# A change to a kernel

A Trainium2 kernel in raw Bass. Each change is traced through the code before it is run; then its result is given, and at the end why.

## The inputs

The reference program's inputs, by name, type and shape:

~~~text
L0_attn_x: float32 [8, 1024, 128]
L0_attn_ln_w: float32 [128]
L0_attn_ln_b: float32 [128]
L0_attn_in_proj_w: float32 [128, 800]
L0_attn_conv_w: float32 [512, 4]
L0_attn_conv_b: float32 [512]
L0_attn_dt_bias: float32 [32]
L0_attn_A_log: float32 [32]
L0_attn_D_skip: float32 [32]
L0_attn_rms_w: float32 [256]
L0_attn_out_proj_w: float32 [256, 128]
L0_attn_mlp_w1: float32 [128, 512]
L0_attn_mlp_b1: float32 [512]
L0_attn_mlp_w2: float32 [512, 128]
L0_attn_mlp_b2: float32 [128]
L0_ffn_Wr: float32 [128, 8]
L0_ffn_br: float32 [8]
L0_ffn_W1: float32 [8, 128, 512]
L0_ffn_b1: float32 [8, 512]
L0_ffn_W2: float32 [8, 512, 128]
L0_ffn_b2: float32 [8, 128]
~~~

## The kernel

This version passes the check below. Parts that the changes do not touch are left out, as marked.

~~~python
from contextlib import ExitStack
import concourse.bass as bass
from concourse import mybir
F32 = mybir.dt.float32
BF16 = mybir.dt.bfloat16
I32 = mybir.dt.int32
U32 = mybir.dt.uint32
ALU = mybir.AluOpType
ACT = mybir.ActivationFunctionType
AX = mybir.AxisListType
P = 128
SEQS, LEN, D = 8, 1024, 128
# ... lines 13 to 15 left out
HEADS, HD, INNER, STATE = 32, 8, 256, 128
TAPS = 4
HALO = TAPS - 1
XBLK = HALO + P
CONV = INNER + 2 * STATE
# ... lines 21 to 35 left out
def need(eng, sem, t, back=0):
    value = t + 1 - back
    if not isinstance(value, int) or value > 0:
        eng.wait_ge(sem, value)
carrier = [None]
def need_apart(eng, sem, t, back=0):
    need(eng, sem, t, back)
# ... lines 43 to 60 left out
def build(nc, x, ln_w, ln_b, in_proj_w, conv_w, conv_b, dt_bias, A_log, D_skip, rms_w, out_proj_w,
# ... lines 62 to 65 left out
    with ExitStack() as ctx:
        ctx.enter_context(nc.allow_non_contiguous_dma(reason="columns of a few hundred biases, one element a partition"))
        def sb(name, shape, dt=F32):
            return ctx.enter_context(nc.sbuf_tensor(name, shape, dt))
        stage_sems = []
        carrier[0] = nc.alloc_semaphore(name="carrier")
        def sem(name):
            s = nc.alloc_semaphore(name=name)
            stage_sems.append(s)
            return s
# ... lines 76 to 85 left out
        zrow = sb("zrow", [P, 8 * D])
        filled = nc.alloc_semaphore(name="filled")
        spilled = nc.alloc_semaphore(name="spilled")
        lnw = sb("lnw", [P, 1])
        lnb = sb("lnb", [P, 1])
        b1_col = sb("b1_col", [P, NF])
        brow = sb("brow", [P, EXPERTS])
        b2row = sb("b2row", [P, D])
        dskip = sb("dskip", [P, HEADS])
        w_in = sb("w_in", [P, CONV])
        tap_w = sb("tap_w", [P, 4, TAPS])
        tap_b = sb("tap_b", [P, 4])
        w_z = sb("w_z", [P, INNER])
        w_dt = sb("w_dt", [P, HEADS])
        w_out = sb("w_out", [P, 2, D])
        w_m1 = sb("w_m1", [P, FF])
        w_m2 = sb("w_m2", [P, NF, D])
        w_r = sb("w_r", [P, EXPERTS])
        mean = sb("mean", [P, TILES])
        rstd = sb("rstd", [P, TILES])
        ssq = sb("ssq", [P, TILES])
        token_of, choice_of = (sb(n, [P, COLS], U32) for n in ("token_of", "choice_of"))
        is_other, is_first = (sb(n, [P, COLS]) for n in ("is_other", "is_first"))
        logits = sb("logits", [P, TILES, EXPERTS])
        arena = sb("arena", [P, 72 * XBLK])
        xT = arena[:, :].rearrange("p (t c) -> p t c", c=XBLK)
        x1 = arena[:, 0:TILES * D].rearrange("p (t d) -> p t d", d=D)
        arena2 = sb("arena2", [P, TILES * ROWLEN])
        dec = arena2[:, 0:4 * TILES * HEADS].rearrange("p (f t h) -> p f t h", f=4, h=HEADS)
        pre, post, gapA, gapB = (dec[:, f] for f in range(4))
        rows = arena2[:, :].rearrange("p (t c) -> p t c", c=ROWLEN)
        arena3 = sb("arena3", [P, TILES * D])
        proj = arena3[:, :].rearrange("p (t d) -> p t d", d=D)
# ... lines 119 to 124 stand in the diff
        minus_m, mr = sb("minus_m", [P, TILES]), sb("mean_rstd", [P, TILES])
        with ExitStack() as st:
            st.callback(stage_over)
            def sbt(name, shape, dt=F32):
                return st.enter_context(nc.sbuf_tensor(name, shape, dt))
            def pst(name, shape):
                return st.enter_context(nc.psum_tensor(name, shape, F32))
            ONACT = 2
# ... lines 133 to 139 stand in the diff
            hc = sbt("n_hc", [P, SEQS - ONACT, D])
            stats = sbt("n_stats", [P, TILES, 6])
            sd2, scale2, sd1, shift2 = (sbt("n_" + n, [P, TILES]) for n in ("sd2", "scale2", "sd1", "shift2"))
# ... lines 143 to 148 left out
            alog, expa, aneg = (sbt("n_" + n, [P, HEADS]) for n in ("alog", "expa", "aneg"))
            pT = [pst(f"n_pT{k}", [P, 2, 512]) for k in range(2)]
            pR, pX = pst("n_pR", [P, 512]), pst("n_pX", [P, 512])
            pE = [pst(f"n_pE{k}", [P, 512]) for k in range(2)]
            pC = [pE[0][:, :], pE[1][:, :], pT[0][:, 0, :], pT[0][:, 1, :]]
            pG = [[pT[1][:, 0, :], pT[1][:, 1, :], pR[:, :], pX[:, :]], pC]
            s_x = [sem(f"n_x{g}") for g in range(STEPS)]
            (loaded, s_first, s_zrow, s_mask, s_ident, s_ones, s_masks, s_eps, s_stat, s_agg, s_root, s_sc, s_sh, s_hna, s_hc, s_hnp,
             s_turn, s_aff, s_halo, s_raw, s_raws, s_back, s_rawr, s_min, s_exp, s_ln, s_a, s_neg, s_dt, s_da, s_pc, s_post, s_pre,
             s_pg, s_gap, s_fin, s_all, s_fold) = (
                 sem("n_" + n) for n in (
# ... lines 160 to 166 stand in the diff
            def flat(f, q):
                return f[:, QT * q:QT * (q + 1), :].rearrange("p t h -> p (t h)")
            def flat_all(f):
                return f.rearrange("p t h -> p (t h)")
            @block.sync
# ... lines 172 to 182 stand in the diff
                         (brow[:, :], br.partition_broadcast(P)),
                         (b2row[:, :], mlp_b2.partition_broadcast(P)),
                         (w_m1[:, :], mlp_w1),
                         (w_m2[:, :, :], mlp_w2.rearrange("(c p) d -> p c d", p=P)),
                         (w_r[:, :], Wr)]
                assert len(loads) == LOADS
                for dst, src in loads:
                    sp.dma_start(dst, src).then_inc(loaded, 16)
                zeros = choice.rearrange("(n p r) d -> n p (r d)", p=P, r=8)
                sp.wait_ge(s_zrow, 1)
                for n in range(2 * TOKENS // (8 * P)):
                    sp.dma_start(zeros[n], zrow[:, :]).then_inc(filled, 16)
                sp.wait_ge(loaded, 16 * LOADS)
                need(sp, s_dt, QUARTERS - 1)
                sp.dma_start(decays[0], flat_all(dt)).then_inc(spilled, 16)
                need(sp, s_da, QUARTERS - 1)
                sp.dma_start(decays[1], flat_all(da)).then_inc(spilled, 16)
            @block.gpsimd
            def _(g_):
# ... lines 202 to 209 left out
                g_.memset(xT[:, 0:SEQS, 0:HALO], 0.0).then_inc(s_halo, 1)
# ... lines 211 to 229 left out
                def apply(g):
                    t = slice(SEQS * g + ONACT, SEQS * (g + 1))
                    wide = [P, SEQS - ONACT, D]
# ... lines 233 to 238 left out
                    g_.tensor_tensor(hn[:, g % 2, ONACT:SEQS, :], hc[:, :, :], scale2[:, t].unsqueeze(2).broadcast_to(wide),
                                     ALU.mult).then_inc(s_hnp, 1)
                def halo(g):
                    need(g_, s_aff, g)
                    g_.tensor_copy(xT[:, group(g + 1), 0:HALO], xT[:, group(g), P:XBLK]).then_inc(s_halo, 1)
# ... lines 244 to 254 left out
            def _(pe):
                def idle(count):
                    for _ in range(count):
                        pe.matmul(pE[1][:, :], ones[:, :], zrow[:, 0:512], start=True, stop=True)
                def turn(g):
                    need(pe, s_hna, g)
                    need(pe, s_hnp, g)
                    need(pe, s_aff, g, 2)
# ... lines 263 to 268 stand in the diff
                    for c in range(4):
                        t = QT * q + 4 * c
                        i = pe.matmul(pR[HEADS * c:HEADS * (c + 1), :], w_dt[:, :], xT[:, t:t + 4, HALO:XBLK], start=True, stop=True)
                    i.then_inc(s_raw, 1)
                def back(q):
                    need(pe, s_raws, q)
                    need(pe, s_rawr, q, 1)
                    by_tile = pX[:, :].rearrange("p (c j h) -> p j c h", c=4, h=HEADS)
                    for j in range(4):
                        i = pe.transpose(by_tile[:, j], raws[:, q % 2, P * j:P * (j + 1)], ident[:, :])
# ... lines 279 to 284 stand in the diff
                def gaps(h):
                    c0, c1, c2 = 2 * QC * h, 2 * QC * h + QC, 2 * QC * h + 2 * QC
                    da_all = flat_all(da)
# ... lines 288 to 294 left out
                    rows_of(3, c1 - QC // 2, c2 - QC // 2, 3, 0, True).then_inc(s_pg, 1)
                    pe.wait_ge(s_pg, 2 * h + 1)
# ... lines 297 to 303 left out
                    i.then_inc(s_pg, 1)
                pe.wait_ge(s_ones, 1)
                pe.wait_ge(s_zrow, 1)
                idle(WARM)
# ... lines 308 to 313 stand in the diff
                    if g >= 3 and g % 2:
                        back(g // 2 - 1)
                raw(QUARTERS - 1)
                back(QUARTERS - 1)
# ... lines 318 to 327 left out
            def _(a):
                first = [(lnw[:, :], ln_w.rearrange("(p a) -> p a", a=1)),
                         (lnb[:, :], ln_b.rearrange("(p a) -> p a", a=1)),
                         (w_dt[:, :], in_proj_w[:, INNER + CONV:INNER + CONV + HEADS]),
                         (dtb[:, :], dt_bias.partition_broadcast(P)),
                         (alog[:, :], A_log.partition_broadcast(P))]
                assert len(first) == FIRST
                for dst, src in first:
                    a.dma_start(dst, src).then_inc(s_first, 16)
                a.wait_ge(s_eps, 2)
                a.activation(warm[:, :], eps[:, :], ACT.Sqrt, bias=eps2[:, 0:1])
                def root(g):
                    need(a, s_agg, g)
                    a.activation(sd2[:, group(g)], mv[:, group(g), 1], ACT.Sqrt, bias=eps2[:, 0:1], scale=1.0 + EPS).then_inc(s_root, 1)
                def apply(g):
                    need(a, s_sh, g)
                    need(a, s_turn, g, 2)
                    for b in range(ONACT):
                        t = SEQS * g + b
                        i = a.activation(hn[:, g % 2, b, :], xall[:, t, :], ACT.Identity, bias=shift2[:, t:t + 1], scale=scale2[:, t:t + 1])
                    i.then_inc(s_hna, 1)
                def affine(g):
                    need(a, s_turn, g)
                    for h in range(2):
                        t = SEQS * g + 4 * h
# ... lines 353 to 358 stand in the diff
                    a.activation(raws[:, q % 2, :], pR[:, :], ACT.Copy).then_inc(s_raws, 1)
                def exp(q):
                    need(a, s_min, q)
                    a.activation(flat(work, q), flat(work, q), ACT.Exp).then_inc(s_exp, 1)
                def ln(q):
                    need(a, s_exp, q)
                    a.activation(flat(work, q), flat(work, q), ACT.Ln, bias=1.0).then_inc(s_ln, 1)
                def powers(q):
                    need(a, s_pc, q)
                    a.activation(flat(pre, q), pC[q], ACT.Exp, scale=-1.0).then_inc(s_pre, 1)
# ... lines 369 to 374 stand in the diff
                        a.wait_ge(s_first, 16 * FIRST)
                    if g >= 2:
                        affine(g - 2)
# ... lines 378 to 382 left out
                a.activation(sd1[:, :], mv[:, :, 1], ACT.Sqrt, bias=eps[:, 0:1]).then_inc(s_root, 1)
# ... lines 384 to 394 left out
                for h in range(2):
                    a.wait_ge(s_pg, 2 * h + 2)
                    for dst, q, bank in ((gapA, 2 * h, 0), (gapB, 2 * h, 1), (gapB, 2 * h + 1, 2), (gapA, 2 * h + 1, 3)):
                        a.activation(flat(dst, q), pG[h][bank], ACT.Exp).then_inc(s_gap, 1)
            @block.vector
            def _(v):
                def statistics(g):
                    v.wait_ge(s_x[g], 16)
                    for b in range(SEQS):
                        i = v.bn_stats(stats[:, SEQS * g + b, :], xall[:, SEQS * g + b, :])
                    i.then_inc(s_stat, 1)
                def moments(g):
                    need(v, s_stat, g)
                    for b in range(SEQS):
                        i = v.bn_aggr(mv[:, SEQS * g + b, :], stats[:, SEQS * g + b, :])
# ... lines 410 to 421 left out
                                    dtb[:, :].unsqueeze(1).broadcast_to([P, QT, HEADS]), ALU.add).then_inc(s_rawr, 1)
                def lesser(q):
# ... lines 424 to 429 stand in the diff
                                           op0=ALU.max, op1=ALU.add).then_inc(s_dt, 1)
                    need(v, s_dt, q)
# ... lines 432 to 436 left out
                for g in range(STEPS):
# ... lines 438 to 443 left out
                    if g == 6:
                        v.wait_ge(s_first, 16 * FIRST)
# ... lines 446 to 448 left out
                invert(STEPS - 1)
                shift(STEPS - 1)
# ... lines 451 to 456 stand in the diff
                v.tensor_scalar(aneg[:, :], expa[:, :], -1.0, None, ALU.mult).then_inc(s_neg, 1)
                biased(2)
                lesser(2)
# ... lines 460 to 465 stand in the diff
                for q in range(QUARTERS):
# ... lines 467 to 472 stand in the diff
            PAIRS = TILES // G2
            W = G2 * P
            WI = G2 * INNER
            BACK = SEQS // G2
            def sbt(name, shape, dt=F32):
# ... lines 478 to 484 stand in the diff
            bt = sbt("s_bt", [P, 2, W])
# ... lines 486 to 492 stand in the diff
            y2 = sbt("s_y2", [P, WI])
            zs = sbt("s_zs", [P, 2, WI])
            yg = sbt("s_yg", [P, 2, WI])
            sq = sbt("s_sq", [P, G2, INNER])
# ... lines 497 to 500 left out
            inverse = sbt("s_inverse", [P, 1])
            farthest = sbt("s_farthest", [P, 1])
# ... lines 503 to 511 stand in the diff
            s_far, s_ext, s_inv, s_all, s_row = (sem("s_" + n) for n in ("far", "ext", "inv", "all", "row"))
            s_xf, s_mr, s_mm = (sem("s_" + n) for n in ("xfirst", "mr", "mm"))
            block = st.enter_context(nc.Block())
# ... lines 515 to 523 left out
            def columns(m):
                return pU[m % 2][:, 0:G2 * XBLK].rearrange("p (t c) -> p t c", c=XBLK)
            def by_tile(ap):
                return ap.rearrange("p (t c) -> p t c", t=G2)
            def mine(p):
                q = G2 * (p % BACK)
                return state[:, q:q + G2, :].rearrange("p t c -> p (t c)")
            @block.sync
            def _(sp):
                sp.dma_start(x_first[:, :, :], x.rearrange("b (s p) d -> s p b d", p=P)[0]).then_inc(s_xf, 16)
            @block.gpsimd
            def _(g):
                def carry_a(p):
                    need(g, s_py, p, 3)
                    need(g, s_ua, p, 3)
                    need(g, s_st, p, BACK)
                    g.tensor_tensor(heads(sa[:, p % 3, :]), heads(mine(p)), spread(gapA, p), ALU.mult).then_inc(s_sa, 1)
                def scale(p):
                    need(g, s_xt, p)
                    need(g, s_py, p, 3)
                    g.tensor_tensor(heads(xa[:, p % 3, :]), heads(xt[:, p % 2, :]), spread(pre, p), ALU.mult).then_inc(s_xa, 1)
                def skip(p):
                    need(g, s_y2, p, 4)
                    g.tensor_tensor(dx[:, p % 4, :].rearrange("p (t h c) -> p t h c", t=G2, c=HD),
                                    xt[:, p % 2, :].rearrange("p (t h c) -> p t h c", t=G2, c=HD),
                                    dskip[:, :].unsqueeze(1).unsqueeze(3).broadcast_to([P, G2, HEADS, HD]), ALU.mult).then_inc(s_dx, 1)
                def gated(p):
                    need(g, s_y1, p)
                    need(g, s_dx, p)
                    need(g, s_yg, p, 1)
                    g.tensor_tensor(y2[:, :], y1[:, p % 2, :], dx[:, p % 4, :], ALU.add).then_inc(s_y2, 1)
                    need(g, s_y2, p)
                    need(g, s_zs, p)
                    need(g, s_sq, G2 * p + 1, 2 * G2)
                    need(g, s_pyt, p, 2)
                    g.tensor_tensor(yg[:, p % 2, :], y2[:, :], zs[:, p % 2, :], ALU.mult).then_inc(s_yg, 1)
# ... lines 560 to 589 stand in the diff
                def gram(p):
                    need(pe, s_bs, p)
                    need(pe, s_cs, p)
                    need(pe, s_zs, p, 2)
                    for t in range(G2):
                        r = slice(P * t, P * (t + 1))
                        i = pe.matmul(pG[:, r], bs[:, p % 2, r], cs[:, p % 3, r], start=True, stop=True)
                    i.then_inc(s_pg, 1)
                def project_z(p):
                    need(pe, s_gm, p + 1 if p + 1 < PAIRS else p)
                    for t in range(G2):
                        i = pe.matmul(pG[:, INNER * t:INNER * (t + 1)], xT[:, G2 * p + t, HALO:XBLK], w_z[:, :], start=True, stop=True)
                    i.then_inc(s_pz, 1)
                def states(p):
                    need(pe, s_bt, p)
                    need(pe, s_xa, p)
                    need(pe, s_st, p, 1)
                    for t in range(G2):
                        for c in range(2):
                            r = slice(CHUNK * c, CHUNK * (c + 1))
                            i = pe.matmul(pS[c][:, INNER * t:INNER * (t + 1)], bt[r, p % 2, P * t:P * (t + 1)],
                                          xa[r, p % 3, INNER * t:INNER * (t + 1)], start=True, stop=True)
                    i.then_inc(s_ps, 1)
                def outputs(p):
                    need(pe, s_gm, p)
                    need(pe, s_y1, p, 1)
                    for t in range(G2):
                        n = slice(INNER * t, INNER * (t + 1))
                        pe.matmul(pY[:, n], gm[:, p % 3, P * t:P * (t + 1)], xa[:, p % 3, n], start=(t == 0), stop=False,
                                  skip_group_check=True)
                    need(pe, s_sa, p)
                    need(pe, s_sb, p)
                    for t in range(G2):
                        n = slice(INNER * t, INNER * (t + 1))
                        for c, carried in enumerate((sa[:, p % 3, n], sB[:, p % 2, n])):
                            r = slice(CHUNK * c, CHUNK * (c + 1))
                            i = pe.matmul(pY[r, n], cs[:, p % 3, P * t + CHUNK * c:P * t + CHUNK * (c + 1)], carried, start=False, stop=True,
                                          skip_group_check=True)
                    i.then_inc(s_py, 1)
# ... lines 629 to 634 left out
                def out_project(p):
                    need(pe, s_yt, p)
                    for t in range(G2):
                        for c in range(2):
                            r = INNER * t + P * c
# ... lines 640 to 644 left out
                need(pe, s_bt, PAIRS - 1)
                pe.transpose(pTr[0:1, 0:P], farther[:, :], ident[:, :]).then_inc(s_row, 1)
            @block.scalar
# ... lines 648 to 653 stand in the diff
                            need(a, s_ptb, p, 2)
# ... lines 655 to 670 stand in the diff
                    need(a, s_ptx, p)
                    need(a, s_xa, p, 2)
                    need(a, s_dx, p, 2)
                    a.activation(xt[:, p % 2, :], pTr[:, 0:WI], ACT.Silu).then_inc(s_xt, 1)
                def silu_bt(p):
                    need(a, s_ptb, p)
                    need(a, s_ps, p, 2)
                    a.activation(bt[:, p % 2, :], pTr[:, 0:W], ACT.Silu).then_inc(s_bt, 1)
# ... lines 679 to 686 left out
                def squares(p):
                    for t in range(G2):
                        need(a, s_sq, G2 * p + t, G2)
                        a.activation(sq[:, t, :], yg[:, p % 2, INNER * t:INNER * (t + 1)], ACT.Square,
                                     accum_out=ssq[:, G2 * p + t:G2 * p + t + 1]).then_inc(s_sq, 1)
                def projected(p):
# ... lines 693 to 695 left out
                    a.activation(proj[:, G2 * p:G2 * (p + 1), :].rearrange("p t d -> p (t d)"), pO[:, 0:W], ACT.Copy).then_inc(s_o, 1)
                def residual_first(p):
# ... lines 698 to 703 left out
                    for i in range(2):
                        t = 2 * q + i
                        a.activation(res[:, q, i, :], x_first[:, t, :], ACT.Identity, bias=minus_m[:, t:t + 1], scale=rstd[:, t:t + 1])
                staged([(0, first_tap(0)), (0, first_tap(1)), (1, silu_b), (1, silu_c), (5, projected), (1, silu_x), (0, first_tap(2)),
                        (0, first_tap(3)), (1, silu_bt), (4, turned), (4, squares), (2, silu_z), (2, residual_first)])
            @block.vector
# ... lines 710 to 718 stand in the diff
                    return stage
                def mask(p):
                    need(v, s_pg, p)
                    need(v, s_py, p, 3)
                    v.tensor_tensor(by_tile(gm[:, p % 3, :]), by_tile(pG[:, 0:W]), causal[:, :].unsqueeze(1).broadcast_to([P, G2, P]),
                                    ALU.mult).then_inc(s_gm, 1)
                def add_a(p):
                    need(v, s_ps, p)
                    need(v, s_sa, p)
                    v.tensor_tensor(pS[0][:, 0:WI], sa[:, p % 3, :], pS[0][:, 0:WI], ALU.add).then_inc(s_ua, 1)
                def carry_b(p):
                    need(v, s_ua, p)
                    need(v, s_py, p, 2)
                    v.tensor_tensor(heads(sB[:, p % 2, :]), heads(pS[0][:, 0:WI]), spread(gapB, p), ALU.mult).then_inc(s_sb, 1)
                def add_b(p):
                    need(v, s_sb, p)
                    v.tensor_tensor(mine(p), sB[:, p % 2, :], pS[1][:, 0:WI], ALU.add).then_inc(s_st, 1)
                def scaled(p):
                    need(v, s_py, p)
                    need(v, s_y2, p, 2)
                    v.tensor_tensor(heads(y1[:, p % 2, :]), heads(pY[:, 0:WI]), spread(post, p), ALU.mult).then_inc(s_y1, 1)
                def extremes_of(p):
# ... lines 741 to 749 left out
                    if p == 15:
                        v.wait_ge(s_ext, 2)
                        v.reciprocal(inverse[:, :], extreme[:, 1:2]).then_inc(s_inv, 1)
# ... lines 753 to 760 stand in the diff
                v.wait_ge(s_all, 2)
                v.tensor_scalar(steep[0:1, :], farthest[0:1, :], STEEP, None, ALU.is_gt).then_inc(s_all, 1)
        is_steep = nc.values_load(steep[0:1, 0:1], min_val=0, max_val=1,
                                  skip_runtime_bounds_check_because="a comparison wrote it")
        with nc.If(is_steep > 0):
            with ExitStack() as st:
                st.callback(stage_over)
                def sbt(name, shape, dt=F32):
                    return st.enter_context(nc.sbuf_tensor(name, shape, dt))
                def pst(name, shape=[P, 512]):
                    return st.enter_context(nc.psum_tensor(name, shape, F32))
# ... lines 772 to 774 left out
                cv = sbt("g_cv", [P, 4, P])
                xs, bs, cs, bt, ud, ed, wt = (sbt("g_" + n, [P, P]) for n in ("xs", "bs", "cs", "bt", "ud", "ed", "wt"))
                gram_ = sbt("g_gram", [P, P])
                xt, zs, xd, xr, dx, y0, y1, y2, yg, sq, yt = (sbt("g_" + n, [P, INNER]) for n in (
                    "xt", "zs", "xd", "xr", "dx", "y0", "y1", "y2", "yg", "sq", "yt"))
                da_t, e_upto, e_after, e_all = (sbt("g_" + n, [P, HEADS]) for n in ("da", "eupto", "eafter", "eall"))
                state = sbt("g_state", [P, SEQS, INNER])
                decayed = sbt("g_decayed", [P, INNER])
                pU = [pst("g_pU0"), pst("g_pU1")]
                pTr, pG, pD, pY, pS, pO = (pst("g_" + n) for n in ("pTr", "pG", "pD", "pY", "pS", "pO"))
                (s_masks, s_const, s_done, s_u, s_tap, s_xs, s_b, s_c, s_z, s_pz, s_ptr, s_xt, s_bt, s_da, s_sums, s_exp, s_pg,
                 s_g, s_xd, s_xr, s_dx, s_ud, s_pd, s_ed, s_w, s_py, s_pi, s_ps, s_dec, s_ya, s_yb, s_yc, s_yg, s_pyt, s_yt,
                 s_po) = (sem("g_" + n) for n in (
                     "masks", "const", "done", "u", "tap", "xs", "b", "c", "z", "pz", "ptr", "xt", "bt", "da", "sums", "exp", "pg",
                     "g", "xd", "xr", "dx", "ud", "pd", "ed", "w", "py", "pi", "ps", "dec", "ya", "yb", "yc", "yg", "pyt", "yt",
                     "po"))
                s_dts = sem("g_dts")
                block = st.enter_context(nc.Block())
# ... lines 793 to 801 left out
                def _(sp):
                    sp.wait_ge(spilled, 32)
                    sp.dma_start(dts.rearrange("p t h -> p (t h)"), decays[0]).then_inc(s_dts, 16)
                    sp.dma_start(das.rearrange("p t h -> p (t h)"), decays[1]).then_inc(s_dts, 16)
# ... lines 806 to 815 left out
                def _(pe):
                    pe.wait_ge(s_masks, 4)
                    with pe.Fori(0, TILES) as t:
# ... lines 819 to 823 left out
                        i.then_inc(s_u, 1)
                        need(pe, s_xs, t)
                        pe.matmul(pG[:, P:P + INNER], xs[:, :], w_z[:, :], start=True, stop=True).then_inc(s_pz, 1)
                        pe.wait_ge(s_tap, 4 * t + 4)
# ... lines 828 to 839 left out
                        pe.matmul(pG[:, 0:P], bs[:, :], cs[:, :], start=True, stop=True).then_inc(s_pg, 1)
                        need_apart(pe, s_xd, t)
                        with pe.Fori(0, HEADS) as h:
# ... lines 843 to 846 left out
                            pe.matmul(pY[:, bass.ds(HD * h, HD)], wt[:, :], xd[:, bass.ds(HD * h, HD)],
                                      start=True, stop=True).then_inc(s_py, 1)
                        pe.matmul(pS[:, 0:INNER], cs[:, :], at_tile(state, t & (SEQS - 1)), start=True, stop=True).then_inc(s_pi, 1)
                        need(pe, s_xr, t)
                        need(pe, s_ya, t)
                        pe.matmul(pS[:, INNER:2 * INNER], bt[:, :], xr[:, :], start=True, stop=True).then_inc(s_ps, 1)
# ... lines 853 to 861 left out
                def _(a):
                    with a.Fori(0, TILES) as t:
                        need(a, s_u, t)
                        for m in range(4):
                            i = a.activation(cv[:, m, :], pU[m // 2][:, XBLK * (m % 2):XBLK * (m % 2) + P], ACT.Identity,
                                             bias=tap_b[:, m:m + 1], scale=tap_w[:, m, 0:1])
                        i.then_inc(s_tap, 1)
                        need(a, s_pz, t)
                        a.activation(zs[:, :], pG[:, P:P + INNER], ACT.Silu).then_inc(s_z, 1)
                        need(a, s_ptr, t)
                        a.activation(xt[:, :], pTr[:, 0:INNER], ACT.Silu).then_inc(s_xt, 1)
                        a.activation(bt[:, :], pTr[:, INNER:3 * P], ACT.Silu).then_inc(s_bt, 1)
                        a.activation(bs[:, :], cv[:, 2, :], ACT.Silu).then_inc(s_b, 1)
                        a.activation(cs[:, :], cv[:, 3, :], ACT.Silu).then_inc(s_c, 1)
# ... lines 876 to 889 left out
                def _(v):
                    v.memset(state[:, :, :], 0.0).then_inc(s_const, 1)
# ... lines 892 to 895 left out
                    with v.Fori(0, TILES) as t:
                        need(v, s_u, t)
                        v.tensor_copy(xs[:, :], xT[:, bass.ds(t, 1), HALO:XBLK].rearrange("p a c -> p (a c)")).then_inc(s_xs, 1)
                        v.tensor_copy(da_t[:, :], at_tile(das, t)).then_inc(s_da, 1)
                        for tap in range(1, TAPS):
                            v.wait_ge(s_tap, 4 * t + tap)
# ... lines 902 to 905 left out
                            i.then_inc(s_tap, 1)
                        need(v, s_xt, t)
                        v.tensor_tensor(heads(xd[:, :]), heads(xt[:, :]), over_channels(at_tile(dts, t)), ALU.mult).then_inc(s_xd, 1)
                        v.tensor_tensor(heads(dx[:, :]), heads(xt[:, :]), over_channels(dskip[:, :]), ALU.mult).then_inc(s_dx, 1)
# ... lines 910 to 920 left out
                        v.tensor_tensor(heads(y0[:, :]), heads(pS[:, 0:INNER]), over_channels(e_upto[:, :]), ALU.mult).then_inc(s_ya, 1)
                        need(v, s_ya, t)
                        v.tensor_tensor(y1[:, :], y0[:, :], pY[:, 0:INNER], ALU.add).then_inc(s_yb, 1)
                        need(v, s_yb, t)
                        v.tensor_tensor(y2[:, :], y1[:, :], dx[:, :], ALU.add).then_inc(s_yc, 1)
# ... lines 926 to 932 left out
                        v.tensor_tensor(mine, decayed[:, :], pS[:, INNER:2 * INNER], ALU.add).then_inc(s_done, 1)
        with ExitStack() as st:
# ... lines 935 to 937 left out
            def sbt(name, shape, dt=F32):
                return st.enter_context(nc.sbuf_tensor(name, shape, dt))
            def pst(name, shape=[P, 512]):
                return st.enter_context(nc.psum_tensor(name, shape, F32))
# ... lines 942 to 958 left out
            s_x = [sem(f"m_x{k}") for k in range(2)]
            (s_r, s_res, s_h0, s_h0b, s_pT, s_hT, s_ph, s_h1a, s_h1b, s_pm, s_at, s_un, s_x1, s_xl, s_keep, s_px, s_xlT, s_pl,
             s_lg, s_hn) = (sem("m_" + n) for n in (
                 "r", "res", "h0", "h0b", "pT", "hT", "ph", "h1a", "h1b", "pm", "at", "un", "xone", "xl", "keep", "px",
                 "xlT", "pl", "lg", "hn"))
            s_ph2 = sem("m_ph2")
            s_extra2 = sem("m_extra2")
            s_st = [sem(f"m_st{i}") for i in range(3)]
            s_var = [sem(f"m_var{i}") for i in range(3)]
            s_sd = [sem(f"m_sd{i}") for i in range(3)]
            s_rs = [sem(f"m_rs{i}") for i in range(3)]
# ... lines 970 to 974 left out
            def _(sp):
                for k in range(2):
                    sp.dma_start(rows[:, bass.ds(SEQS * k, SEQS), 0:D], x_v[k]).then_inc(s_x[k], 16)
                with sp.Fori(1, STEPS // 2) as j:
                    for k in range(2):
                        sp.wait_ge(s_x[k], 16 * j)
# ... lines 981 to 998 left out
            def _(a):
                def root(n):
                    def stage(g, m):
# ... lines 1002 to 1004 left out
                        a.activation(sd[:, n, k], mv[:, n, k, :, 1], ACT.Sqrt, bias=eps[:, 0:1]).then_inc(s_sd[n], 1)
# ... lines 1006 to 1015 left out
                def turned(g, m):
                    need(a, s_pT, g)
                    need(a, s_ph, g, NB)
                    a.activation(hT[:, m % NB, :], pT[:, 0:N], ACT.Identity, bias=lnb[:, 0:1], scale=lnw[:, 0:1]).then_inc(s_hT, 1)
                def relus(g, m):
                    need(a, s_pm, g, NB)
                    for half_, (ready, done) in enumerate(((s_ph, s_h1a), (s_ph2, s_h1b))):
                        need(a, ready, g)
                        for c in range(2 * half_, 2 * half_ + 2):
                            ins = a.activation(h1[:, m % NB, c, :], pH[half_][:, N * (c % 2):N * (c % 2 + 1)], ACT.Relu,
                                               bias=b1_col[:, c:c + 1])
# ... lines 1027 to 1031 left out
                a.activation(sd_y[:, :], ssq[:, :], ACT.Sqrt, bias=eps[:, 0:1], scale=1.0 / INNER).then_inc(s_extra2, 1)
                skewed8(a, [(0, centre_x), (1, root(0)), (7, root(1)), (10, root(2)), (3, turned), (12, turned_xl), (4, relus)])
            @block.vector
            def _(v):
                def x1_of(g):
                    return lambda i: x1[:, bass.ds(G * g + i, 1), :].rearrange("p a d -> p (a d)")
                def statistics(n, of):
                    def stage(g, m):
# ... lines 1040 to 1043 left out
                        ins.then_inc(s_st[n], 1)
# ... lines 1045 to 1146 left out
        with ExitStack() as st:
            st.callback(stage_over)
            def sbt(name, shape, dt=F32):
                return st.enter_context(nc.sbuf_tensor(name, shape, dt))
            def pst(name, shape=[P, 512]):
                return st.enter_context(nc.psum_tensor(name, shape, F32))
# ... lines 1153 to 1168 left out
            s_hot, s_mm, s_rows = sem("r_hot"), sem("r_mm"), sem("r_rows")
            s_here, s_high, s_low, s_bits = (sem("r_" + n) for n in ("here", "high", "low", "bits"))
# ... lines 1171 to 1185 left out
            s_c, s_v, s_ex, s_exp, s_q, s_pg, s_tot, s_end, s_off, s_pos, s_pi, s_go = (
                sem("r_" + n) for n in ("c", "v", "ex", "exp", "q", "pg", "tot", "end", "off", "pos", "pi", "go"))
            s_digit, s_cand, s_later, s_found, s_cnt_v, s_cnt_a, s_hi, s_low_i, s_lo, s_fine = (
                sem("r_" + n) for n in ("digit", "cand", "later", "found", "cnt_v", "cnt_a", "hi", "low_i", "lo", "fine"))
            LOW = 7
            COARSE, FINE = 10, 4
# ... lines 1192 to 1251 left out
            def _(sp):
                rows_d = table.rearrange("(p s b) c -> s p b c", s=STEPS, p=P)
                sp.wait_ge(s_go, 2)
                for step in range(STEPS):
                    sp.dma_start(rows_d[step], rows[:, SEQS * step:SEQS * (step + 1), :]).then_inc(s_rows, 16)
                sp.wait_ge(s_rows, 16 * STEPS)
            @block.scalar
            def _(a):
# ... lines 1260 to 1262 left out
                a.activation(lo[:, :], lo_i[:, :], ACT.Copy, scale=2.0 ** -LOW).then_inc(s_lo, 1)
                def counted_above(i):
                    need(a, s_cand, i)
                    a.wait_ge(*((s_hi, 1) if i < COARSE else (s_fine, 1)))
                    src = hi if i < COARSE else fine
# ... lines 1268 to 1272 left out
                def low_digit(j, k):
# ... lines 1274 to 1276 left out
                    a.activation(digits[:, k, :, 1, :], here[:, k], ACT.Identity, scale=own[:, 0:1]).then_inc(s_low, 1)
                sets(a, low_digit)
            @block.tensor
            def _(pe):
                for q in range(4):
                    pe.wait_ge(s_q, q + 1)
                    pe.transpose(pG[:, P * q:P * (q + 1)], gq[:, q, :], ident[:, :]).then_inc(s_pg, 1)
# ... lines 1284 to 1307 left out
            def _(v):
# ... lines 1309 to 1340 left out
                v.wait_ge(s_pg, 4)
# ... lines 1342 to 1347 left out
                def counts(i):
                    need(v, s_cand, i)
                    src = hi if i < COARSE else fine
# ... lines 1351 to 1451 left out
        with ExitStack() as st:
# ... lines 1453 to 1464 left out
            def sbt(name, shape, dt=F32):
                return st.enter_context(nc.sbuf_tensor(name, shape, dt))
            def pst(name, shape=[P, 512]):
                return st.enter_context(nc.psum_tensor(name, shape, F32))
# ... lines 1469 to 1491 left out
            s_in = [sem(f"c_in{g}") for g in range(GROUPS)]
            (s_ys2, s_st, s_var, s_nm, s_sd, s_rs, s_sh, s_yna, s_ot, s_out) = (
                sem("c_" + n) for n in ("ys", "st", "var", "minus", "sd", "rs", "shift", "yna", "ot", "out"))
# ... lines 1495 to 1510 left out
            s_we = [sem("e_we0"), sem("e_we1")]
            s_xg = [sem(f"e_xg{k}") for k in range(RING)]
            s_scat = [sem(f"e_scat{k}") for k in range(RING)]
            (s_rows, s_turned, s_bias, s_g1, s_g2, s_gate, s_pt, s_xgT, s_ph, s_h, s_po, s_o, s_pb, s_yo) = (
                sem("e_" + n) for n in ("rows", "turned", "bias", "g1", "g2", "gate", "pt", "xgT", "ph", "h", "po", "o", "pb", "yo"))
# ... lines 1516 to 1529 left out
            def _(sp):
                sp.dma_start(brows[0:EXPERTS * NF, :], b1.rearrange("e (c p) -> (e c) p", p=P)).then_inc(s_rows, 16)
                sp.dma_start(brows[EXPERTS * NF:NR, :], b2).then_inc(s_rows, 16)
                for e in range(EXPERTS):
                    if e >= 2:
                        need(sp, s_po, STEP * (e - 1) - 1)
                    sp.dma_start(we1[:, e % 2, :], W1[e]).then_inc(s_we[e % 2], 16)
                    sp.dma_start(we2[:, e % 2], W2[e].rearrange("(c p) d -> p c d", p=P)).then_inc(s_we[e % 2], 16)
                for n in range(TOTAL - RING, TOTAL):
                    sp.wait_ge(s_scat[n % RING], 16 * blocks_upto(n))
                def load(g):
                    sp.dma_start(ys[:, of_group(g)], part(first_v, g)).then_inc(s_in[g], 16)
                    sp.dma_start(yb[:, of_group(g)], part(other_v, g)).then_inc(s_in[g], 16)
                def store(g):
                    need(sp, s_ot, g)
                    sp.dma_start(part(out_v, g), ys[:, of_group(g)]).then_inc(s_out, 16)
                in_turn(GROUPS, [(0, load), (8, store)])
                sp.wait_ge(s_out, 16 * GROUPS)
# ... lines 1548 to 1613 left out
            def _(a):
                def silus(n):
                    need(a, s_po, n, 2)
                    w = P * sizes[n]
                    for c in range(NF):
                        f = NF * expert(n) + c
                        need(a, s_ph, NF * n + c)
                        a.activation(hb[:, n % 2, c, 0:w], pH[c][:, 0:w], ACT.Silu, bias=bcols[:, f:f + 1]).then_inc(s_h, 1)
                def outs(n):
# ... lines 1623 to 1626 left out
                    a.activation(oT[:, n % 2, 0:w], pO[:, 0:w], ACT.Identity, bias=bcols[:, f:f + 1]).then_inc(s_o, 1)
# ... lines 1628 to 1631 left out
                def rooted(g):
                    need(a, s_var, g)
                    w = widths[g]
                    a.activation(c_sd[:, g, 0:w], c_mv[:, g, 0:w, 1], ACT.Sqrt, bias=eps[:, 0:1]).then_inc(s_sd, 1)
# ... lines 1636 to 1643 left out
            def _(v):
# ... lines 1645 to 1666 left out
                def moments(g):
# ... lines 1668 to 1671 left out
                    ins.then_inc(s_st, 1)
# ... lines 1673 to 1703 left out
~~~

## The check

Each version is built for the chip and then run in the instruction-level simulator with its race detector on. The run must end, and the outputs must be finite and agree with the reference within bounds. A version can fail by a data race, a semaphore race, a deadlock, NaN or inf, wrong values, a read of memory that it has not written, or a refusal by the build. The simulator fills memory that was never written with NaN and refuses most reads of bytes that still belong to an earlier tile.

## Change 1, to the kernel above

~~~diff
--- before.py
+++ after.py
@@ -119,6 +119,8 @@
         tmp = arena3[:, :].rearrange("p (f t h) -> p f t h", f=4, h=HEADS)
         dt, da, tail, work = (tmp[:, f] for f in range(4))
         mv = sb("moments", [P, TILES, 2])
+        cv = sb("s_cv", [P, 2, 4, 2 * P])
+        state = sb("s_state", [P, SEQS, INNER])
         FRONT = 4
         x_first = sb("x_first", [P, SEQS, D])
         res = sb("m_res", [P, FRONT, 2, D])
@@ -133,7 +135,7 @@
             QUARTERS = STEPS // 2
             QT = TILES // QUARTERS
             QC = QT * HEADS
-            LOADS, FIRST = 13, 5
+            LOADS, FIRST, CONVS = 10, 5, 3
             WARM = 9
             xall = sbt("n_x", [P, TILES, D])
             hn = sbt("n_hn", [P, 2, SEQS, D])
@@ -160,7 +162,12 @@
                      "loaded", "first", "zrow", "mask", "ident", "ones", "masks", "eps", "stat", "agg", "root", "sc", "sh", "hna", "hc",
                      "hnp", "turn", "aff", "halo", "raw", "raws", "back", "rawr", "min", "exp", "ln", "a", "neg", "dt", "da", "pc", "post",
                      "pre", "pg", "gap", "fin", "all", "fold"))
+            s_convs, s_pu, s_whole, s_shifted = (sem("n_" + n) for n in ("convs", "pu", "whole", "shifted"))
             x_v = x.rearrange("b (s p) d -> s p b d", p=P)
+            def first_pair(f):
+                return f.rearrange("p (t c) -> p t c", t=2)
+            def first_u(m):
+                return pE[m // 2][:, 2 * P * (m % 2):2 * P * (m % 2 + 1)]
             block = st.enter_context(nc.Block())
             def group(g):
                 return slice(SEQS * g, SEQS * (g + 1))
@@ -172,11 +179,12 @@
             def _(sp):
                 for g in range(STEPS):
                     sp.dma_start(xall[:, group(g), :], x_v[g]).then_inc(s_x[g], 16)
+                for dst, src in ((w_in[:, :], in_proj_w[:, INNER:INNER + CONV]),
+                                 (tap_w[:, :, :], conv_w.rearrange("(m p) k -> p m k", p=P)),
+                                 (tap_b[:, :], conv_b.rearrange("(m p) -> p m", p=P))):
+                    sp.dma_start(dst, src).then_inc(s_convs, 16)
                 loads = [(wo[:, :, :], out_proj_w.rearrange("(c p) d -> p c d", p=P)),
                          (rmsw[:, :], rms_w.rearrange("(c p) -> p c", p=P)),
-                         (w_in[:, :], in_proj_w[:, INNER:INNER + CONV]),
-                         (tap_w[:, :, :], conv_w.rearrange("(m p) k -> p m k", p=P)),
-                         (tap_b[:, :], conv_b.rearrange("(m p) -> p m", p=P)),
                          (dskip[:, :], D_skip.partition_broadcast(P)),
                          (w_z[:, :], in_proj_w[:, 0:INNER]),
                          (b1_col[:, :], mlp_b1.rearrange("(c p) -> p c", p=P)),
@@ -263,6 +271,10 @@
                     for b in range(SEQS):
                         i = pe.transpose(pT[g % 2][:, b // 4, P * (b % 4):P * (b % 4 + 1)], hn[:, g % 2, b, :], ident[:, :])
                     i.then_inc(s_turn, 1)
+                def project_first(m):
+                    pe.wait_ge(s_convs, 16 * CONVS)
+                    need(pe, s_aff, 0)
+                    pe.matmul(first_u(m), w_in[:, P * m:P * (m + 1)], xT[:, 0:2, HALO:XBLK], start=True, stop=True).then_inc(s_pu, 1)
                 def raw(q):
                     need(pe, s_aff, 2 * q + 1)
                     need(pe, s_raws, q, 1)
@@ -279,6 +291,8 @@
                     i.then_inc(s_back, 1)
                 def sums(q):
                     need(pe, s_da, q)
+                    if q < 2:
+                        pe.wait_ge(s_shifted, 6 * (q + 1))
                     if q >= 2:
                         need(pe, s_aff, STEPS - 1)
                     pe.matmul(pC[q], centre[:, :], flat(da, q), start=True, stop=True).then_inc(s_pc, 1)
@@ -308,6 +322,8 @@
                 pe.wait_ge(s_first, 16 * FIRST)
                 pe.wait_ge(s_ident, 1)
                 for g in range(STEPS):
+                    if 3 <= g < 7:
+                        project_first(g - 3)
                     turn(g)
                     if g >= 2 and g % 2 == 0:
                         raw(g // 2 - 1)
@@ -353,6 +369,10 @@
                         i = a.activation(xT[:, t:t + 4, HALO:XBLK], pT[g % 2][:, h, :].rearrange("p (t c) -> p t c", c=P),
                                          ACT.Identity, bias=lnb[:, 0:1], scale=lnw[:, 0:1])
                     i.then_inc(s_aff, 1)
+                def whole_tap(m):
+                    need(a, s_pu, m)
+                    a.activation(first_pair(cv[:, 0, m, :]), first_pair(first_u(m)), ACT.Identity,
+                                 bias=tap_b[:, m:m + 1], scale=tap_w[:, m, TAPS - 1:TAPS]).then_inc(s_whole, 1)
                 def kept(q):
                     need(a, s_raw, q)
                     need(a, s_back, q, 2)
@@ -369,6 +389,10 @@
                     a.activation(flat(post, q), pC[q], ACT.Exp).then_inc(s_post, 1)
                 for g in range(STEPS):
                     root(g)
+                    if g == 4:
+                        a.wait_ge(s_convs, 16 * CONVS)
+                    if g >= 4:
+                        whole_tap(g - 4)
                     if g >= 1:
                         apply(g - 1)
                     if g == 2:
@@ -424,6 +448,18 @@
                     need(v, s_rawr, q)
                     v.scalar_tensor_tensor(out=flat(work, q), in0=flat(dt, q), scalar=-1.0, in1=flat(dt, q),
                                            op0=ALU.mult, op1=ALU.min).then_inc(s_min, 1)
+                def shifted_taps(m0):
+                    need(v, s_whole, m0 + 1)
+                    k = 3 * m0
+                    for tap in range(TAPS - 2, -1, -1):
+                        by = TAPS - 1 - tap
+                        for m in (m0, m0 + 1):
+                            if by > 1:
+                                v.wait_ge(s_shifted, k - 1)
+                            to = first_pair(cv[:, 0, m, :])[:, :, by:P]
+                            v.scalar_tensor_tensor(out=to, in0=first_pair(first_u(m))[:, :, 0:P - by], scalar=tap_w[:, m, tap:tap + 1], in1=to,
+                                                   op0=ALU.mult, op1=ALU.add).then_inc(s_shifted, 1)
+                            k += 1
                 def decay(q):
                     need(v, s_ln, q)
                     v.scalar_tensor_tensor(out=flat(dt, q), in0=flat(dt, q), scalar=0.0, in1=flat(work, q),
@@ -451,6 +487,8 @@
                 biased(1)
                 lesser(1)
                 v.tensor_copy(mean[:, :], mv[:, :, 0]).then_inc(s_all, 1)
+                v.wait_ge(s_convs, 16 * CONVS)
+                shifted_taps(0)
                 need(v, s_root, STEPS)
                 v.reciprocal(rstd[:, :], sd1[:, :]).then_inc(s_all, 1)
                 v.wait_ge(s_a, 1)
@@ -460,6 +498,7 @@
                 v.wait_ge(loaded, 16 * LOADS)
                 for c in range(2):
                     v.tensor_scalar(w_out[:, c, :], wo[:, c, :], rmsw[:, c:c + 1], None, ALU.mult).then_inc(s_fold, 1)
+                shifted_taps(2)
                 v.wait_ge(s_neg, 1)
                 biased(3)
                 lesser(3)
@@ -467,6 +506,7 @@
                     decay(q)
                 for q in range(QUARTERS):
                     weighted(q)
+                v.memset(state[:, :, :], 0.0)
         with ExitStack() as st:
             st.callback(stage_over)
             G2 = 2
@@ -478,7 +518,6 @@
                 return st.enter_context(nc.sbuf_tensor(name, shape, dt))
             def pst(name, shape=[P, 512]):
                 return st.enter_context(nc.psum_tensor(name, shape, F32))
-            cv = sbt("s_cv", [P, 2, 4, W])
             bs = sbt("s_bs", [P, 2, W])
             cs = sbt("s_cs", [P, 3, W])
             xt = sbt("s_xt", [P, 2, WI])
@@ -486,7 +525,6 @@
             xa = sbt("s_xa", [P, 3, WI])
             dx = sbt("s_dx", [P, 4, WI])
             gm = sbt("s_gm", [P, 3, W])
-            state = sbt("s_state", [P, SEQS, INNER])
             sa = sbt("s_sa", [P, 3, WI])
             sB = sbt("s_sb", [P, 2, WI])
             y1 = sbt("s_y1", [P, 2, WI])
@@ -503,9 +541,9 @@
             pU = [pst("s_pU0"), pst("s_pU1")]
             pS = [pst("s_pSa"), pst("s_pSb")]
             pTr, pG, pY, pO = (pst("s_" + n) for n in ("pTr", "pG", "pY", "pO"))
-            (s_z0, s_ptx, s_ptb, s_xt, s_bt, s_bs, s_cs, s_pg, s_gm, s_xa, s_dx, s_ps, s_sa, s_ua, s_sb, s_st, s_py, s_y1,
+            (s_ptx, s_ptb, s_xt, s_bt, s_bs, s_cs, s_pg, s_gm, s_xa, s_dx, s_ps, s_sa, s_ua, s_sb, s_st, s_py, s_y1,
              s_y2, s_pz, s_zs, s_yg, s_sq, s_pyt, s_yt, s_po, s_o) = (sem("s_" + n) for n in (
-                 "zero", "ptx", "ptb", "xt", "bt", "bs", "cs", "pg", "gm", "xa", "dx", "ps", "sa", "ua", "sb", "st", "py", "y1",
+                 "ptx", "ptb", "xt", "bt", "bs", "cs", "pg", "gm", "xa", "dx", "ps", "sa", "ua", "sb", "st", "py", "y1",
                  "y2", "pz", "zs", "yg", "sq", "pyt", "yt", "po", "o"))
             s_u, s_tap0, s_tap1, s_tap2, s_tap3 = ([sem(f"s_{n}{m}") for m in range(4)] for n in ("u", "ta", "tb", "tc", "td"))
             s_tap = [s_tap0, s_tap1, s_tap2, s_tap3]
@@ -560,30 +598,31 @@
                 g.tensor_tensor(mr[:, :], mean[:, :], rstd[:, :], ALU.mult).then_inc(s_mr, 1)
                 g.wait_ge(s_mr, 1)
                 g.tensor_scalar(minus_m[:, :], mr[:, :], -1.0, None, ALU.mult).then_inc(s_mm, 1)
-                g.wait_ge(s_z0, 1)
                 staged([(1, carry_a), (1, scale), (3, gated), (1, skip)])
             @block.tensor
             def _(pe):
                 def project(m):
                     def stage(p):
+                        if p == 0:
+                            return
                         if m < 2:
-                            need(pe, s_tap[3][m + 2], p, 1)
+                            need(pe, s_tap[3][m + 2], p, 2)
                         else:
-                            need(pe, s_tap[3][m - 2], p)
+                            need(pe, s_tap[3][m - 2], p, 1)
                         pe.matmul(pU[m % 2][:, 0:G2 * XBLK], w_in[:, P * m:P * (m + 1)],
                                   xT[:, G2 * p:G2 * (p + 1), :].rearrange("p t c -> p (t c)"), start=True, stop=True).then_inc(s_u[m], 1)
                     return stage
                 def turn_x(p):
                     need(pe, s_bt, p, 1)
-                    need(pe, s_tap[3][0], p)
-                    need(pe, s_tap[3][1], p)
+                    need(pe, s_tap[3][0], p, 1)
+                    need(pe, s_tap[3][1], p, 1)
                     for t in range(G2):
                         for m in range(2):
                             i = pe.transpose(pTr[:, INNER * t + P * m:INNER * t + P * (m + 1)], cv[:, p % 2, m, P * t:P * (t + 1)], ident[:, :])
                     i.then_inc(s_ptx, 1)
                 def turn_b(p):
                     need(pe, s_xt, p)
-                    need(pe, s_tap[3][2], p)
+                    need(pe, s_tap[3][2], p, 1)
                     for t in range(G2):
                         i = pe.transpose(pTr[:, P * t:P * (t + 1)], cv[:, p % 2, 2, P * t:P * (t + 1)], ident[:, :])
                     i.then_inc(s_ptb, 1)
@@ -648,6 +687,8 @@
             def _(a):
                 def first_tap(m):
                     def stage(p):
+                        if p == 0:
+                            return
                         if m < 2:
                             need(a, s_ptx, p, 2)
                         elif m == 2:
@@ -655,16 +696,16 @@
                             need(a, s_bs, p, 2)
                         else:
                             need(a, s_cs, p, 2)
-                        need(a, s_u[m], p)
+                        need(a, s_u[m], p, 1)
                         a.activation(by_tile(cv[:, p % 2, m, :]), columns(m)[:, :, 0:P], ACT.Identity,
                                      bias=tap_b[:, m:m + 1], scale=tap_w[:, m, 0:1]).then_inc(s_tap[0][m], 1)
                     return stage
                 def silu_b(p):
-                    need(a, s_tap[3][2], p)
+                    need(a, s_tap[3][2], p, 1)
                     need(a, s_pg, p, 2)
                     a.activation(bs[:, p % 2, :], cv[:, p % 2, 2, :], ACT.Silu).then_inc(s_bs, 1)
                 def silu_c(p):
-                    need(a, s_tap[3][3], p)
+                    need(a, s_tap[3][3], p, 1)
                     need(a, s_py, p, 3)
                     a.activation(cs[:, p % 3, :], cv[:, p % 2, 3, :], ACT.Silu).then_inc(s_cs, 1)
                 def silu_x(p):
@@ -710,9 +751,11 @@
             def _(v):
                 def taps(m0):
                     def stage(p):
+                        if p == 0:
+                            return
                         for tap in range(1, TAPS):
                             for m in (m0, m0 + 1):
-                                need(v, s_tap[tap - 1][m], p)
+                                need(v, s_tap[tap - 1][m], p, 1)
                                 v.scalar_tensor_tensor(out=by_tile(cv[:, p % 2, m, :]), in0=columns(m)[:, :, tap:tap + P],
                                                        scalar=tap_w[:, m, tap:tap + 1], in1=by_tile(cv[:, p % 2, m, :]),
                                                        op0=ALU.mult, op1=ALU.add).then_inc(s_tap[tap][m], 1)
@@ -753,8 +796,6 @@
                     if p == 16:
                         v.wait_ge(s_inv, 1)
                         v.tensor_tensor(farther[:, :], inverse[:, :], extreme[:, 0:1], ALU.max).then_inc(s_all, 1)
-                v.memset(state[:, :, :], 0.0).then_inc(s_z0, 1)
-                v.wait_ge(s_z0, 1)
                 staged([(0, extremes_of), (0, taps(0)), (1, mask), (3, scaled), (0, taps(2)), (2, add_a), (2, carry_b), (2, add_b)])
                 v.wait_ge(s_row, 1)
                 v.tensor_reduce(farthest[0:1, :], pTr[0:1, 0:P], AX.X, ALU.max).then_inc(s_all, 1)
~~~

### Trace

1. Hunks in order.
 - `cv` (2·4·256 fp32 = 8192 B) and `state` (8·256 fp32 = 8192 B) become whole-kernel buffers.
 - `LOADS` goes 13 to 10, and `CONVS` = 3.
 - Four first-stage semaphores are added, with views `first_pair` and `first_u(m)` in banks `pE[0]`/`pE[1]`.
 - Three loads move to `s_convs`.
 - PE gains `project_first`, and `sums` gains a wait on `s_shifted`. The calls sit at PE g=3..6.
 - ACT gains `whole_tap` at g=4..7.
 - DVE gains `shifted_taps(0)`, `shifted_taps(2)` and a memset of `state`.
 - The scan stage drops its own `cv`, `state` and `s_z0`. Its `project`, `first_tap` and `taps` skip p=0, and the `s_tap[3]`, `s_u` and `s_tap[tap-1]` waits drop by one.

2. Loads. Thirteen entries minus three is ten, so `assert len(loads) == LOADS` holds. `s_convs` receives 3·16 = 48. PE, ACT and DVE each wait for 48 before touching `w_in`, `tap_w` or `tap_b`: PE in `project_first`, ACT at g==4 before `whole_tap(0)`, DVE before `shifted_taps(0)`. That is the full count, which the Trainium skill's DMA page requires before data counts as landed. The scan stage reads the same buffers only after these waits and the block's end.

3. Arithmetic of pair 0. Tiles 0 and 1 are step 0 of sequences 0 and 1, and their halo is the memset zero. The old form was out[c] = sum of tap·u[c+tap] over 131 columns, three of them halo. The new form takes tap 3 at token c, then tap 2 from c-1, tap 1 from c-2 and tap 0 from c-3, since `by = TAPS - 1 - tap` gives 1, 2, 3. The target is columns by..127 and the source 0..127-by. The halo projection is zero and there is no bias before the taps, so the values agree apart from rounding order. Shapes: `first_u` is 256 columns (1 KiB of a 2 KiB bank), rhs is [128, 2, 128], and `first_pair` splits 256 into 2·128.

4. Bank `pE[0]`: can PE's `project_first(1)` write while ACT reads `first_u(0)`? PE issues it at g=4, after `turn(3)`, which waits `s_hna` >= 4. The fourth `s_hna` comes from ACT `apply(3)` at ACT g=4, queued behind `whole_tap(0)`. The skill gives ScalarE as strict FIFO, so the read is ahead of that increment. The same holds for `pE[1]`: `project_first(3)` at g=6 follows `turn(5)`, which needs `apply(5)` of ACT g=6, behind `whole_tap(2)`. `project_first(2)` at PE g=5 goes to `pE[1]`, while `whole_tap(1)` reads `pE[0]`. Each projection starts and stops alone, so a later start clearing a bank's bits loses no data, because nothing accumulates there.

5. DVE against ACT and PE. `shifted_taps(0)` waits `s_whole` >= 2: both `pE[0]` readers on ACT have finished, and `whole_tap(2)`, `whole_tap(3)` use the other bank. `shifted_taps(2)` waits for 4. PE's next printed write to `pE[0]` is `sums(0)`, waiting `s_shifted` >= 6. For `pE[1]` it is `sums(1)`, waiting for 12. The printed `idle(WARM)` writes `pE[1]` long before, on PE's own queue. Whether another `idle` stands in the left-out PE lines cannot be seen.

6. `s_shifted` by hand, m0=0. Tap 2 takes increments 1 and 2. Tap 1 for m=0 has k=2 and waits 1, its own previous write; m=1 has k=3 and waits 2. Tap 0 waits 3, then 4. The total is 6. For m0=2, k starts at 6; tap 1 has k=8 and waits 7, then 8; tap 0 waits 9 and 10; the total is 12. Each read after write is covered. Operands: one PSUM tensor, one SBUF tensor, a [P,1] fp32 scalar, in place at identical addresses; all legal.

7. Does the new coupling form a cycle? `whole_tap(0)` (ACT g=4) needs PE at g=3 before `turn(3)`; PE has then done `raw(0)`, which needs `affine(1)` of ACT g=3. `whole_tap(1)` (ACT g=5) needs PE past `turn(3)` and `back(0)`. `turn(3)` needs `apply(3)` of ACT g=4; `back(0)` needs `kept(0)`, whose call is in left-out lines. It must be at ACT g<=4 (and `kept(1)` at g<=6). PE's `back(g // 2 - 1)` at odd g fits a `kept` at g=3, 5, 7; nothing printed contradicts that. `whole_tap(2)` needs PE past `turn(4)`, fed by `apply(4)` at ACT g=5. `sums` waits `s_da`; no printed wait makes `shifted_taps` depend on it, so its new waits add no printed cycle.

8. `state` handover. The old memset was followed by `s_z0` waits on DVE and Pool. Now it is DVE's last first-stage instruction with no increment, and `carry_a(0)` on Pool reads it in the next `nc.Block()`. The block boundary orders them, as `res`, written by ACT without an increment, also needs. `state` overlaps no view of an arena. `cv[:, 0]` is handed over the same way, and its writes are complete because DVE finished them.

9. Scan-stage counts.
 - p=0: `turn_x`, `turn_b`, `silu_b`, `silu_c` ask for value 0 and read slot 0, filled in the first stage.
 - p=1: `project(0)` asks 0 (pU unused), `project(2)` asks `s_tap[3][0]` >= 1, `first_tap` asks `s_u` >= 1, `taps` ask 1, and `silu_b` asks 1.
 - p=2, slot 0 again: `first_tap(0)` asks `s_ptx` >= 1, m=2 asks `s_bs` >= 1, and m=3 asks `s_cs` >= 1. `project(0)` asks `s_tap[3][2]` >= 1, pair 1's read.
 - p=31: `project(0)` asks 30 and `turn_x` asks 31, the final total. The shifts agree everywhere; `s_ptx`, `s_bs` and `s_cs` still count pair 0, so their unchanged waits are right.

10. Names and space. `s_z0` and its string `"zero"` are both removed, so the tuple keeps its length. The late `state` and `cv` of the steep stage rebind only after the scan is built. The scan stage's space is unchanged. The others grow by 16 KiB; `ROWLEN` and several allocations are left out, so no total can be formed. The visible first-stage buffers stay under the roughly 208 KiB the skill gives.

11. Weighing. No printed line yields a fault. The riskiest new access is PE's `project_first(1)` into the bank ACT reads for `first_u(0)`, closed by `need(pe, s_hna, g)` in `turn(3)`. Residual doubt lies in where `kept` stands, in any later `idle`, and in the space of the later stages. The forecast is a pass.

Verdict before the run: it passes the check (chance of passing: 82 in 100).

### Result

The version passed the check.

## Why change 1 passed

A near version deadlocked:

~~~text
DeadlockException: Deadlock detected!
simulate(): machine quiescent with 15 timeline(s) still parked — deadlock:
  Core 0: ACT waits for PE, PE waits for ACT.
  The program has branches, so an instruction said to be still to come may never run.
  Core 0: ACT is stuck at I-436 (Activation, kernel.py:374): n_pu (Sem150) is 0 and must be >= 1. PE I-270 (Matmult, kernel.py:277) would add 1, but comes 10 instructions after I-259, where PE is stuck; 3 more 
~~~

From that version to this one:

~~~diff
--- before.py
+++ after.py
@@ -323,7 +323,7 @@
                 pe.wait_ge(s_ident, 1)
                 for g in range(STEPS):
-                    turn(g)
                     if 3 <= g < 7:
                         project_first(g - 3)
+                    turn(g)
                     if g >= 2 and g % 2 == 0:
                         raw(g // 2 - 1)
~~~

The easiest place to break was the coupling between the PE and ACT queues at step 3. ACT at `g == 4` issues `whole_tap(0)` before `apply(3)`. `whole_tap(0)` waits for `n_pu` >= 1, which only `project_first(0)` supplies. `turn(3)` on PE waits `need(pe, s_hna, g)`, that is `s_hna` >= 4, and the fourth increment comes from `apply(3)`. PE must therefore issue `project_first(0)` before `turn(3)`. The passing version does so, with `if 3 <= g < 7:` / `project_first(g - 3)` standing above `turn(g)`.

The near version has `turn(g)` first. PE then waits for `apply(3)`, ACT waits in front of it for the projection, and neither moves. The message matches: ACT is stuck at I-436 with `n_pu` 0, and the needed I-270 is 10 instructions after I-259, where PE is stuck. I-259 is likely the start of `turn(3)`; the message does not name PE's semaphore.

The deciding rule comes from the code and the message: each engine takes its own instructions in program order, so a wait cannot be met by an increment that is queued behind a wait depending on it.

The same order keeps `pE[0]` safe. `project_first(1)` follows `turn(3)`, hence `apply(3)`, which stands behind `whole_tap(0)` on ACT. The skill gives ScalarE as strict FIFO.

The trace in hindsight. The forecast was right. Step 7 decided it: "`whole_tap(0)` (ACT g=4) needs PE at g=3 before `turn(3)`" is exactly what the near version violates. Step 4 closed the bank reuse with the same wait.

Step 10 is false where it says "so the tuple keeps its length": both the names and the strings fall from 27 to 26, and they still match.

The placement of `kept` in step 7, a possible later `idle` in step 5 and the space total in step 10 rested on left-out lines. The pass shows that none of them fails in this build and simulator run. Behaviour on a chip was not run.

To carry over. When work is added to two in-order engine queues that already feed each other, list for each new wait what stands ahead of its increment on the other queue, and check that none of it needs something queued behind the new wait.
